# A change to a kernel

A Trainium2 kernel in raw Bass. Each change is traced through the code before it is run; then its result is given, and at the end why.

## The inputs

From the reference program:

~~~python
kernel_name = 'mk_xattn_seq_d2_seqx_r4_508bf0'
~~~

The reference program's inputs, by name, type and shape:

~~~text
x: float32 [2, 512, 256]
ctx_1024: float32 [2, 1024, 256]
L0_xattn_sa_wq: float32 [256, 256]
L0_xattn_sa_bq: float32 [256]
L0_xattn_sa_wk: float32 [256, 256]
L0_xattn_sa_bk: float32 [256]
L0_xattn_sa_wv: float32 [256, 256]
L0_xattn_sa_bv: float32 [256]
L0_xattn_sa_wo: float32 [256, 256]
L0_xattn_sa_bo: float32 [256]
L0_xattn_ca_wq: float32 [256, 256]
L0_xattn_ca_bq: float32 [256]
L0_xattn_ca_wk: float32 [256, 256]
L0_xattn_ca_bk: float32 [256]
L0_xattn_ca_wv: float32 [256, 256]
L0_xattn_ca_bv: float32 [256]
L0_xattn_ca_wo: float32 [256, 256]
L0_xattn_ca_bo: float32 [256]
L0_xattn_ln1_g: float32 [256]
L0_xattn_ln1_b: float32 [256]
L0_xattn_ln2_g: float32 [256]
L0_xattn_ln2_b: float32 [256]
L0_xattn_ln3_g: float32 [256]
L0_xattn_ln3_b: float32 [256]
L0_xattn_router_w: float32 [256, 8]
L0_xattn_router_b: float32 [8]
L0_xattn_e_w1: float32 [8, 256, 1024]
L0_xattn_e_b1: float32 [8, 1024]
L0_xattn_e_w2: float32 [8, 1024, 256]
L0_xattn_e_b2: float32 [8, 256]
L1_xattn_sa_wq: float32 [256, 256]
L1_xattn_sa_wk: float32 [256, 256]
L1_xattn_sa_wv: float32 [256, 256]
L1_xattn_sa_wo: float32 [256, 256]
L1_xattn_samlp_wg: float32 [256, 1024]
L1_xattn_samlp_wu: float32 [256, 1024]
L1_xattn_samlp_wd: float32 [1024, 256]
L1_xattn_ca_wq: float32 [256, 256]
L1_xattn_ca_wk: float32 [256, 256]
L1_xattn_ca_wv: float32 [256, 256]
L1_xattn_ca_wo: float32 [256, 256]
L1_xattn_camlp_wg: float32 [256, 1024]
L1_xattn_camlp_wu: float32 [256, 1024]
L1_xattn_camlp_wd: float32 [1024, 256]
~~~

## The kernel

This version passes the check below. Parts that the changes do not touch are left out, as marked.

~~~python
from contextlib import ExitStack
import numpy as np
from concourse import mybir
from concourse.bass import DynSlice, IndirectOffsetOnAxis
F32 = mybir.dt.float32
F32R = mybir.dt.float32r
BF16 = mybir.dt.bfloat16
U32 = mybir.dt.uint32
ALU = mybir.AluOpType
ACT = mybir.ActivationFunctionType
AX = mybir.AxisListType
P = 128
B, S, D = 2, 512, 256
SE = 1024
T = B * S
DC = D // P
TB = S // P
# ... lines 18 to 24 left out
SLOT = 256
SLOTS = (TOP * T + E * (SLOT - 1)) // SLOT
ST = SLOT // P
class Signal:
    def __init__(self, sem, known):
        self.sem, self.known, self.count, self.seen = sem, known, 0, {}
    def next(self, label=None, by=1):
        self.count += by
        if label is not None:
            self.seen[label] = self.count
        return self.sem, by
    def mark(self, label):
        self.seen[label] = self.count
    def when(self, label):
        return self.sem, (self.known[label] if self.known is not None else 1)
    def now(self):
        return self.sem, self.count
class Attention:
    def __init__(self, name, heads, nk, causal, group, layer):
        self.name, self.H, self.nk, self.causal, self.G = name, heads, nk, causal, group
        self.HD = D // heads
        self.scale = 1.0 / float(np.sqrt(self.HD))
        self.KT = nk // P
        self.layer = layer
        self.per_job = 2 if nk == S else 1
    def queries_from(self, kt):
        return kt * P if self.causal else 0
    def keys_to(self, qt):
        return (qt + 1) * P if self.causal else self.nk
ATTENTIONS = {
    "sa0": Attention("sa0", 16, S, True, 4, 0),
    "ca0": Attention("ca0", 16, SE, False, 4, 0),
    "sa1": Attention("sa1", 4, S, False, 2, 1),
# ... lines 58 to 64 stand in the diff
KEY_PARTS_R = ((0, 0, 0), (0, 0, 64), (1, 1, 0))
RING = (4, 6)
# ... lines 67 to 77 stand in the diff
    first_at += [len(first)] * 2
    units = [u + (i,) for i, u in enumerate(units)]
    out, at, held = [], 0, []
    for gi, (n, b, g) in enumerate(groups):
        a = ATTENTIONS[n]
        size = unit_at[gi + 1] - unit_at[gi]
        for i in range(unit_at[gi], unit_at[gi + 1]):
            part = (i + 1 - unit_at[gi]) / size
            want = first_at[gi + 1] + int(np.ceil(part * (first_at[gi + 2] - first_at[gi + 1]))) + lead
            while at < min(want, len(first)):
                out.append(first[at])
                at += 1
            out.append(("unit",) + units[i])
            held.append((i + LAG, 0, ("pv",) + units[i]))
            if a.layer and units[i][3] > 0:
                held.append((i + LAG, 1, ("sum",) + units[i]))
            if i + 1 == unit_at[gi + 1]:
                held.append((i + LAG, 2, ("evict", n, b, g)))
                held.append((i + 4, 3, ("norm", n, b, g)))
                if g == a.H // a.G - 1:
                    held.append((i + 8, 3, ("heads", n, b)))
                    held.append((i + 11, 3, ("proj", n, b)))
# ... lines 100 to 109 stand in the diff
            out += inserts.get(i, [])
    out += first[at:]
    out += [x[2] for x in sorted(held)]
    return groups, {u[-1]: u for u in units}, out
def split_steps(name, which, u):
    return [("split", name, which, u, c) for c in range(DC)]
def stack_steps(name, which, u):
    return [("stack", name, which, u, c) for c in range(DC)]
def schedule():
    inserts = {}
    def insert(at, *steps):
        inserts.setdefault(at, []).extend(steps)
    start = [("turn_x", 0)]
    for c in range(DC):
        start += [("split", "sa0", "k", 0, c), ("split", "sa0", "q", 0, c)]
        start += [("stack", "sa0", "k", 0, c), ("stack", "sa0", "q", 0, c)]
    start += [("load", "ctx"), ("load", "rows"), ("turn_x", 1), ("v", "sa0", 0)]
    for u in range(B * SE // S):
        insert(3 + 3 * u, ("turn_ctx", u))
    for c in range(DC):
        insert(16 + 4 * c, ("split", "sa0", "k", 1, c))
        insert(18 + 4 * c, ("split", "sa0", "q", 1, c), ("stack", "sa0", "k", 1, c), ("stack", "sa0", "q", 1, c))
    insert(24, ("load", "wca0"))
    insert(26, ("v", "sa0", 1))
    for i in range(8):
        u, c = i // DC, i % DC
        insert(40 + 6 * i, ("split", "ca0", "k", u, c))
        if u < 2:
            insert(43 + 6 * i, ("stack", "ca0", "k", u, c))
    for t in range(SLOTS):
        insert(104 + 4 * t, ("fill", t))
    insert(90, ("v", "ca0", 0))
    insert(98, ("v", "ca0", 1))
    insert(84, ("split", "ca0", "q", 0, 0), ("stack", "ca0", "q", 0, 0))
    insert(88, ("split", "ca0", "q", 0, 1), ("stack", "ca0", "q", 0, 1))
    insert(134, ("v", "ca0", 2), *stack_steps("ca0", "k", 2))
    insert(146, ("v", "ca0", 3), *stack_steps("ca0", "k", 3))
    insert(158, ("split", "ca0", "q", 1, 0), ("stack", "ca0", "q", 1, 0))
    insert(162, ("split", "ca0", "q", 1, 1), ("stack", "ca0", "q", 1, 1))
    insert(160, ("load", "wsa1"))
    parts = {"A": segment(["sa0", "ca0"], inserts, 6)}
    inserts = {}
    for i, step in enumerate(split_steps("sa1", "k", 1) + split_steps("sa1", "q", 1)):
        insert(i, step)
    insert(6, ("v", "sa1", 1))
    insert(8, ("load", "mlp_sa1"))
# ... lines 156 to 166 stand in the diff
        steps += split_steps("ca1", "q", u)
    steps += [("v", "ca1", u) for u in range(B * SE // S)]
    steps += parts["C"][2] + [("mlp", "ca1"), ("out",)]
    return steps, parts
STEPS, PARTS = schedule()
GROUP_NO = {g: i for groups, _, _ in PARTS.values() for i, g in enumerate(groups)}
SEGMENT = {g[0]: part for part, (groups, _, _) in PARTS.items() for g in groups}
UNITS = {part: units for part, (_, units, _) in PARTS.items()}
LAST_UNIT = {u[0:3]: u for units in UNITS.values() for u in units.values()}
SPLITS = []
for _s in STEPS:
    if _s[0] == "split" and not (ATTENTIONS[_s[1]].layer):
        SPLITS.append(_s[1:])
    if _s[0] == "moe":
        SPLITS += [("ca1", "k", _v, _c) for _v in range(B * SE // S) for _c in range(DC)]
SPLIT_NO = {j: i for i, j in enumerate(SPLITS)}
def program(nc, io, known):
    ctx = ExitStack()
    signals = {}
    with ctx:
        place_of = {}
        def sb(name, shape, dt=F32):
            place_of[name] = -(-nc.sbuf_base // 32) * 32
            return ctx.enter_context(nc.sbuf_tensor(name, shape, dt))
# ... lines 191 to 202 left out
        xT = sb("xT", [P, DC, T])
        xtok = sb("xtok", [P, NT, D])
        ctxT = sb("ctxT", [P, DC, B * SE])
        wset = [sb(f"wset{i}", [P, 4, DC, D]) for i in range(2)]
        arena = sb("arena", [P, 49152], BF16)
        vx = sb("vx", [P, 16 * 272 + 16])
        oT = sb("oT", [P, DC, S])
        parts_f = sb("parts_f", [P, 2, 2, S])
        probs = sb("probs", [P, 4, S])
        sums = sb("sums", [P, S])
        rest = sb("rest", [P, S])
        otok = sb("otok", [P, TB, D])
        negmax = sb("negmax", [P, 2, TB, 4])
# ... lines 216 to 221 stand in the diff
        den_sum = rows[:, 0:2 * S].rearrange("p (j t) -> p j t", j=2)
        prob_bufs = [probs[:, i, :] for i in range(4)] + [rows[:, (2 + i) * S:(3 + i) * S] for i in range(2)]
        stats = sb("stats", [P, TB, 6])
        mv = sb("mv", [P, TB, 2])
        var = sb("var", [P, TB])
        negmean = sb("negmean", [P, TB])
        offset = sb("offset", [P, TB])
        rstd = sb("rstd", [P, TB])
        rw = sb("rw", [P, DC, E])
        rb = sb("rb", [P, E])
# ... lines 232 to 257 left out
        b2 = table(D, D)[0:E]
# ... lines 259 to 263 left out
        ctx_in = arena_f[:, 8192:8192 + 16 * D].rearrange("p (t d) -> p t d", t=16)
# ... lines 265 to 277 left out
        back = arena_f[:, 19456:19456 + TOP * NT * D].rearrange("p (k t d) -> p k t d", k=TOP, t=NT)
        b1S = [arena_f[:, 23552 + 8 * i:23552 + 8 * (i + 1)] for i in range(2)]
        def mlp_weight(name, i):
            at = (8192 if name == "sa1" else 16384) + 2048 * i
# ... lines 282 to 296 left out
        def v_tile(a, b, kt):
            if a.name == "sa0":
                return 8 + b * TB + kt
            return b * a.KT + kt
        def v_head(a, tile, h):
            if a.layer:
                return vx[:, tile * D + h * 64:tile * D + h * 64 + 64]
# ... lines 304 to 315 left out
        a_full = signal("a_full")
# ... lines 317 to 319 left out
        a_free = signal("a_free")
        vec = signal("vec")
        b_free = signal("b_free")
        act_done = signal("act_done")
        pool_done = signal("pool_done")
# ... lines 325 to 342 left out
        def a_slot(key):
            return a_bank[a_turn.get(key, 0)]
        def b_slot(key):
            return b_bank[b_turn.get(key, 0)]
        def before(name, b, g, k=1):
# ... lines 348 to 354 left out
        def _(pe):
# ... lines 356 to 366 left out
            def once(signal_name, sig, label):
                if (signal_name, label) not in waited:
                    waited.add((signal_name, label))
                    pe.wait_ge(*sig.when(label))
            def turn(key, tiles):
# ... lines 372 to 419 left out
            def score_passes(a, b, h, queries, keys, with_shift):
# ... lines 421 to 423 left out
                rows = 99 if with_shift else 96
                return [(q_stack(a, b)[0:rows, h, queries], k_stack(a, b)[0:rows, h, keys])]
            def maxima(step):
                _, name, b, h, qt = step
# ... lines 428 to 431 left out
                if a.layer:
                    once("a_free", a_free, ("split", name, "q", b, h * a.HD // P))
                    if name == "sa1":
                        once("a_free", a_free, ("split", name, "k", b, h * a.HD // P))
                    once("pool_done", pool_done, ("rows", name, b))
                pair = take_a(step)
                nk = a.keys_to(qt)
                for hh in range(a.per_job):
                    for k0 in range(0, nk, 512):
# ... lines 441 to 443 left out
                        for i, (q, k) in enumerate(ps):
# ... lines 445 to 451 left out
            def shift_turn(step):
                _, name, b, g = step
# ... lines 454 to 460 left out
            def unit(step):
                _, name, b, g, kt, j, n = step
# ... lines 463 to 471 left out
                for i, (q, k) in enumerate(ps):
# ... lines 473 to 477 left out
            def product(step):
                _, name, b, g, kt, j, n = step
# ... lines 480 to 482 left out
                if kt == 0 and j == 0:
                    if before(name, b, g, 2):
                        pe.wait_ge(*act_done.when(("evict",) + before(name, b, g, 2)))
# ... lines 486 to 492 left out
            def norm_turn(step):
                _, name, b, g = step
                a = ATTENTIONS[name]
                pair = take_a(step)
                pe.wait_ge(*act_done.when(("evict",) + step[1:]))
# ... lines 498 to 505 left out
                    mm = pe.transpose(pair[:, qt * P:(qt + 1) * P], sums[:, qt * P:(qt + 1) * P], ident[:, :])
                mm.then_inc(*a_full.next(step))
            def heads_turn(step):
                _, name, b = step
                a = ATTENTIONS[name]
                pe.wait_ge(*a_free.when(("norm", name, b, a.H // a.G - 1)))
                turn(step, [otok[:, t, :] for t in range(TB)])
            def output_projection(step):
                _, name, b = step
                pe.wait_ge(*a_free.when(("heads", name, b)))
                w = wset[ATT_NO[name] % 2][:, 3]
# ... lines 517 to 526 stand in the diff
                    once("a_free", a_free, ("turn", "ca0", b))
                pair = take_a(("router",))
                for t in range(NT):
                    for c in range(DC):
                        mm = pe.matmul(pair[:, t * E:(t + 1) * E], xT[:, c, t * P:(t + 1) * P], rw[:, c, :],
                                       start=(c == 0), stop=(c == DC - 1))
                mm.then_inc(*a_full.next(("router",)))
                def slot_turn(s):
                    pair = take_a(("xs", s))
                    pe.wait_ge(*slot_in[s % 2].when(s))
# ... lines 537 to 550 left out
                def slot_result(s):
# ... lines 552 to 554 left out
                    for t in range(ST):
                        for f in range(FC):
                            mm = pe.matmul(pair[:, t * D:(t + 1) * D], hS[s % 2][:, f, t * P:(t + 1) * P],
                                           w2[s % 2][:, f, :], start=(f == 0), stop=(f == FC - 1))
                    mm.then_inc(*a_full.next(("eo", s)))
                def ranks():
                    pair = take_a(("rank",))
                    pe.wait_ge(*vec.when("chosen"))
                    for t in range(NT):
                        pe.matmul(pair[:, (t + 1) * E:(NT + 1) * E], onesb[:, :],
                                  chosenb[:, t, :].unsqueeze(1).to_broadcast([P, NT - t, E]),
# ... lines 566 to 568 left out
                def share_of_b2():
# ... lines 570 to 575 left out
                    for b in range(B):
                        pair = take_a(("b2", b))
                        for t in range(TB):
                            at = (b * TB + t) * P
                            mm = pe.matmul(pair[:, t * D:(t + 1) * D], combT[:, at:at + P], b2[:, :],
# ... lines 581 to 595 left out
            def mlp(name):
# ... lines 597 to 600 left out
                for hf in range(B):
                    pe.wait_ge(*a_free.when(("proj", name, hf)))
                    for f in range(FC):
                        bank = take_b(("g", name, hf, f))
                        for c in range(DC):
                            mm = pe.matmul(bank[:, :], wg[:, c, f * P:(f + 1) * P], xT[:, c, hf * S:(hf + 1) * S],
# ... lines 607 to 632 left out
            for step in STEPS:
# ... lines 634 to 641 left out
                elif kind == "v":
                    _, name, u = step
# ... lines 644 to 668 left out
        def _(dve):
            def copy_T(key, dst):
                dve.wait_ge(*a_full.when(key))
                dve.tensor_copy(dst, a_slot(key)[:, :].rearrange("p (c t) -> p c t", c=DC))\
                   .then_inc(*a_free.next(key))
            def split_in_place(name, which, u, c):
                a = ATTENTIONS[name]
                key = ("split", name, which, u, c)
                dve.wait_ge(*act_done.when(key))
# ... lines 678 to 686 left out
            def split(name, which, u, c):
# ... lines 688 to 690 left out
                dve.wait_ge(*act_done.when(("high", i)))
# ... lines 692 to 694 left out
                else:
                    bias = biasT[name[:2] + "_b" + which]
                    part = parts[:, i % 2]
                    dve.wait_ge(*vec.now())
                    if name == "ca0" and SPLITS[i - 1][0] == "ca0":
                        dve.wait_ge(*pool_done.when(("split", i - 1)))
# ... lines 701 to 705 left out
                    dve.wait_ge(*a_free.now())
                    dve.tensor_copy(part[:, 1, :], rest[:, :]).then_inc(*vec.next())
                    dve.wait_ge(*vec.now())
                    dve.tensor_tensor(part[:, 2, :], rest[:, :], part[:, 1, :], ALU.subtract)\
                       .then_inc(*vec.next(("split", i)))
            def values(name, u):
                a = ATTENTIONS[name]
                key = ("v", name, u)
                dve.wait_ge(*a_full.when(key))
                pair = a_slot(key)
                if a.layer == 0:
                    dve.wait_ge(*load["bias" if name == "sa0" else "rows"].when("all"))
                    for t in range(TB):
                        tile = v_tile(a, u * S // a.nk, u % (a.nk // S) * TB + t)
                        dst = vx[:, tile * 272:tile * 272 + 272].rearrange("p (h d) -> p h d", d=17)[:, :, 0:16]
                        ins = dve.tensor_tensor(dst, pair[:, t * D:(t + 1) * D].rearrange("p (h d) -> p h d", d=16),
                                                row[name[:2] + "_bv"].rearrange("p (h d) -> p h d", d=16),
                                                ALU.add)
                        ins.then_inc(*(a_free.next(key) if t == TB - 1 else vec.next()))
                else:
                    at = u * TB * D
                    dve.tensor_copy(vx[:, at:at + TB * D], pair[:, :]).then_inc(*a_free.next(key))
            def maxima(step):
                _, name, b, h, qt = step
# ... lines 730 to 738 left out
            def shift_parts(step):
                _, name, b, g = step
# ... lines 741 to 744 left out
                rows = a_slot(step)[0:a.G, 0:S]
                if a.layer:
                    dve.tensor_copy(shift_r[0:a.G, 0, :], rows).then_inc(*vec.next())
                    dve.wait_ge(*vec.now())
                    dve.tensor_tensor(shift_r[0:a.G, 1, :], rows, shift_r[0:a.G, 0, :].bitcast(F32), ALU.subtract)\
# ... lines 750 to 752 left out
                dve.tensor_copy(out[:, 0, :], rows).then_inc(*vec.next())
                dve.wait_ge(*vec.now())
                dve.tensor_tensor(sh, rows, out[:, 0, :], ALU.subtract).then_inc(*a_free.next(step))
                dve.wait_ge(*a_free.now())
                dve.tensor_copy(out[:, 1, :], sh).then_inc(*vec.next())
                dve.wait_ge(*vec.now())
                dve.tensor_tensor(out[:, 2, :], sh, out[:, 1, :], ALU.subtract)\
                   .then_inc(*vec.next(step))
            def denominators(step):
                _, name, b, g, kt, j, n = step
                a = ATTENTIONS[name]
                dve.wait_ge(*b_free.when(("unit", SEGMENT[name], n)))
                if kt == 1:
                    if before(name, b, g):
                        dve.wait_ge(*a_full.when(("norm",) + before(name, b, g)))
# ... lines 768 to 771 left out
                dve.tensor_tensor(den_sum[:, j, :], so_far, prob_bufs[n % RING[1]], ALU.add)\
# ... lines 773 to 776 left out
            def normalise(step):
                _, name, b, g = step
                a = ATTENTIONS[name]
                dve.wait_ge(*a_full.when(step))
                pair = a_slot(step)
# ... lines 782 to 788 left out
                if before(name, b, g):
                    dve.wait_ge(*a_free.when(("norm",) + before(name, b, g)))
                dve.reciprocal(rden[:, :, 0:a.G], den).then_inc(*vec.next())
                dve.wait_ge(*vec.now())
                w = a.G * a.HD
                dst = otok[:, :, g * w:(g + 1) * w].rearrange("p t (h d) -> p t h d", d=a.HD)
                for t in range(TB):
                    r = rden[:, t, 0:a.G].unsqueeze(2).to_broadcast([P, a.G, a.HD])
                    ins = dve.tensor_tensor(dst[:, t], o[:, t], r, ALU.mult)
                    ins.then_inc(*(a_free.next(step) if t == TB - 1 else vec.next()))
            def residual(step):
                _, name, b = step
                dve.wait_ge(*a_full.when(step))
                pair = a_slot(step)
                if ATTENTIONS[name].layer:
                    x = xT[:, :, b * S:(b + 1) * S]
# ... lines 805 to 809 left out
                dve.tensor_tensor(x, y, x, ALU.add).then_inc(*a_free.next(step))
            def statistics(name, b):
                for t in range(TB):
                    dve.bn_stats(stats[:, t, :], xtok[:, b * TB + t, :]).then_inc(*vec.next())
                dve.wait_ge(*vec.now())
                for t in range(TB):
                    dve.bn_aggr(mv[:, t, :], stats[:, t, :]).then_inc(*vec.next())
                dve.wait_ge(*vec.now())
                if stats_done:
                    dve.wait_ge(*pool_done.when(("rstd",) + stats_done[-1]))
                stats_done.append((name, b))
# ... lines 821 to 834 stand in the diff
                    dve.wait_ge(*vec.now())
                key = ("router",)
                dve.wait_ge(*a_full.when(key))
                dve.tensor_tensor(lg[:, :, :], a_slot(key)[:, 0:NT * E].rearrange("p (t e) -> p t e", e=E),
                                  rb[:, :].unsqueeze(1).to_broadcast([P, NT, E]), ALU.add)\
                   .then_inc(*a_free.next(key))
                dve.wait_ge(*a_free.now())
                dve.wait_ge(*pool_done.when("router_constants"))
                link(dve.tensor_reduce(small[:, 0, :], lg[:, :, :], AX.X, ALU.max))
                dve.tensor_tensor(lg[:, :, :], lg[:, :, :], small[:, 0, :].unsqueeze(2).to_broadcast([P, NT, E]),
                                  ALU.subtract).then_inc(*vec.next("logits"))
                dve.wait_ge(*act_done.when("router_exp"))
                link(dve.tensor_reduce(small[:, 1, :], lg[:, :, :], AX.X, ALU.add))
                link(dve.reciprocal(small[:, 2, :], small[:, 1, :]))
                link(dve.tensor_tensor(lg[:, :, :], lg[:, :, :], small[:, 2, :].unsqueeze(2).to_broadcast([P, NT, E]),
                                       ALU.mult))
                for t in range(NT):
                    dve.max(best[:, t, :], lg[:, t, :]).then_inc(*vec.next())
                dve.wait_ge(*vec.now())
# ... lines 854 to 857 left out
                dve.wait_ge(*vec.now())
                link(dve.tensor_copy(bestf[:, :, :], besti[:, :, :]))
                dve.wait_ge(*act_done.when("gap_exp"))
                link(dve.tensor_scalar(small[:, 4, :], small[:, 3, :], 1.0, None, ALU.add))
                link(dve.reciprocal(small[:, 4, :], small[:, 4, :]))
                link(dve.tensor_tensor(small[:, 5, :], small[:, 3, :], small[:, 4, :], ALU.mult))
                for k in range(TOP):
                    dve.tensor_tensor(chosen[:, k], expert_no[:, :].unsqueeze(1).to_broadcast([P, NT, E]),
                                      bestf[:, :, k].unsqueeze(2).to_broadcast([P, NT, E]), ALU.is_equal)\
                       .then_inc(*vec.next())
                dve.wait_ge(*vec.now())
                dve.tensor_tensor(chosenb[:, :, :], chosen[:, 0], chosen[:, 1], ALU.add).then_inc(*vec.next("chosen"))
                link(dve.tensor_tensor(comb[:, :, :], chosen[:, 0], small[:, 4, :].unsqueeze(2).to_broadcast([P, NT, E]),
                                       ALU.mult))
                link(dve.tensor_tensor(place[:, :, :], chosen[:, 1], small[:, 5, :].unsqueeze(2).to_broadcast([P, NT, E]),
                                       ALU.mult))
                dve.tensor_tensor(comb[:, :, :], comb[:, :, :], place[:, :, :], ALU.add).then_inc(*vec.next("comb"))
                dve.memset(ends[:, :, :], 0.0).then_inc(*vec.next())
                dve.wait_ge(*a_full.when(("rank",)))
                dve.tensor_copy(rank[:, :, :], a_slot(("rank",))[:, 0:(NT + 1) * E].rearrange("p (t e) -> p t e", e=E))\
                   .then_inc(*a_free.next(("rank",)))
                dve.wait_ge(*a_free.now())
                dve.wait_ge(*vec.now())
                need = ends[:, 0, 4:4 + E]
                link(dve.tensor_scalar(need, rank[:, NT, :], 0.0, None, ALU.is_gt))
                for k in range(1, T // SLOT):
                    link(dve.scalar_tensor_tensor(out=need, in0=rank[:, NT, :], scalar=float(k * SLOT), in1=need,
                                                  op0=ALU.is_gt, op1=ALU.add))
                for i, by in enumerate((1, 2, 4)):
                    link(dve.tensor_tensor(ends[:, i + 1, 4:4 + E], ends[:, i, 4:4 + E],
                                           ends[:, i, 4 - by:4 - by + E], ALU.add))
                link(dve.tensor_tensor(past[:, :, :], ends[0:1, 3, 4:4 + E].unsqueeze(1).to_broadcast([1, SLOTS, E]),
                                       slot_no[:, :].unsqueeze(2).to_broadcast([1, SLOTS, E]), ALU.is_le))
                link(dve.tensor_reduce(slot_ef[:, :], past[:, :, :], AX.X, ALU.add))
                link(dve.tensor_scalar(slot_ef[:, :], slot_ef[:, :], float(E - 1), None, ALU.min))
                dve.tensor_copy(slot_e[:, :], slot_ef[:, :]).then_inc(*vec.next("slot_e"))
                dve.wait_ge(*vec.now())
                link(dve.scalar_tensor_tensor(out=rank[:, 0:NT, :], in0=ends[:, 3, 3:3 + E].unsqueeze(1).to_broadcast([P, NT, E]),
                                              scalar=float(SLOT), in1=rank[:, 0:NT, :], op0=ALU.mult, op1=ALU.add))
                for k in range(TOP):
                    link(dve.tensor_tensor(place[:, :, :], chosen[:, k], rank[:, 0:NT, :], ALU.mult))
                    link(dve.tensor_reduce(placed[:, k, :], place[:, :, :], AX.X, ALU.add))
                dve.tensor_copy(place_no[:, :, :], placed[:, :, :]).then_inc(*vec.next("places"))
                for u in range(B * SE // S):
                    for c in range(DC):
                        split("ca1", "k", u, c)
                dve.wait_ge(*a_full.when(("combT",)))
                dve.tensor_copy(combT[:, :], a_slot(("combT",))[0:E, :]).then_inc(*a_free.next(("combT",)))
                for b in range(B):
# ... lines 907 to 911 left out
                    dve.tensor_tensor(x, a_slot(key)[:, :].rearrange("p (t d) -> p t d", t=TB), x, ALU.add)\
                       .then_inc(*a_free.next(key))
                def slot_turned(s):
                    dve.wait_ge(*a_full.when(("xs", s)))
                    dve.tensor_copy(xST[s % 2], a_slot(("xs", s))[:, 0:DC * SLOT].rearrange("p (c t) -> p c t", c=DC))\
                       .then_inc(*a_free.next(("xs", s)))
                slot_turned(0)
                for s in range(SLOTS):
# ... lines 920 to 925 left out
                    dve.tensor_copy(yS[s % 2], a_slot(key)[:, 0:ST * D].rearrange("p (t d) -> p t d", t=ST))\
                       .then_inc(*a_free.next(key))
            def combine(b):
                dve.wait_ge(*back_in[b].when("all"))
                for k in range(TOP):
                    for t in range(b * TB, (b + 1) * TB):
                        x = xtok[:, t, :]
                        dve.scalar_tensor_tensor(out=x, in0=back[:, k, t, :], scalar=small[:, 4 + k, t:t + 1], in1=x,
                                                 op0=ALU.mult, op1=ALU.add).then_inc(*vec.next(("combined", b)))
                    dve.wait_ge(*vec.now())
            def mlp(name):
                for hf in range(B):
                    for f in range(FC):
# ... lines 939 to 941 left out
                        dve.tensor_tensor(hT[hf][:, f, :], a_slot(key)[:, 0:S], gate[:, f % 2, :], ALU.mult)\
                           .then_inc(*a_free.next(key))
                for hf in range(B):
                    key = ("down", name, hf)
                    dve.wait_ge(*a_full.when(key))
                    x = xT[:, :, hf * S:(hf + 1) * S]
                    dve.tensor_tensor(x, a_slot(key)[:, :].rearrange("p (c t) -> p c t", c=DC), x, ALU.add)\
                       .then_inc(*a_free.next(key))
            dve.wait_ge(*pool_done.when("constants"))
            for step in STEPS:
                kind = step[0]
                if kind == "turn_x":
                    copy_T(step, xT[:, :, step[1] * S:(step[1] + 1) * S])
                elif kind == "split":
                    (split_in_place if ATTENTIONS[step[1]].layer else split)(*step[1:])
                elif kind == "v":
                    values(*step[1:])
# ... lines 959 to 961 left out
                    shift_parts(step)
                elif kind == "sum":
                    denominators(step)
                elif kind == "norm":
                    normalise(step)
                elif kind == "heads":
                    copy_T(step, oT[:, :, :])
                elif kind == "proj":
                    residual(step)
                elif kind == "stats":
# ... lines 972 to 981 stand in the diff
                    combine(step[1])
                elif kind == "mlp":
                    dve.wait_ge(*a_free.now())
                    mlp(step[1])
                    dve.wait_ge(*a_free.now())
                elif kind == "out":
                    for b in range(B):
                        key = ("out", b)
                        dve.wait_ge(*a_full.when(key))
                        dve.tensor_copy(xtok[:, b * TB:(b + 1) * TB, :],
                                        a_slot(key)[:, :].rearrange("p (t d) -> p t d", t=TB))\
                           .then_inc(*a_free.next(key))
        @block.scalar
        def _(act):
            def high_part(name, which, u, c):
                key = ("split", name, which, u, c)
# ... lines 998 to 1001 left out
                if ATTENTIONS[name].layer:
                    act.activation(parts_r[:, i % 2, 0, :], a_slot(key)[:, 0:S], ACT.Identity)\
                       .then_inc(*act_done.next(("high", i)))
                else:
                    if i == 0:
                        act.wait_ge(*load["bias"].when("all"))
                    act.activation(parts[:, i % 2, 0, :], a_slot(key)[:, 0:S], ACT.Identity,
                                   bias=biasT[name[:2] + "_b" + which][:, c:c + 1])\
                       .then_inc(*act_done.next(("high", i)))
            def high_in_place(name, which, u, c):
                a = ATTENTIONS[name]
                key = ("split", name, which, u, c)
                act.wait_ge(*a_full.when(key))
                for h in range(DC * c, DC * c + 2):
# ... lines 1016 to 1020 left out
                    for place in places:
                        act.activation(place, a_slot(key)[at:at + 64, 0:S], ACT.Identity)\
                           .then_inc(*act_done.next(key))
            def exp(step):
                _, name, b, g, kt, j, n = step
# ... lines 1026 to 1037 left out
            def centre(step):
                _, name, b = step
                act.wait_ge(*pool_done.when(("rstd", name, b)))
                for t in range(TB):
                    x = xtok[:, b * TB + t, :]
                    act.activation(x, x, ACT.Identity, scale=rstd[:, t:t + 1], bias=offset[:, t:t + 1])\
                       .then_inc(*act_done.next(step))
            def evict(step):
                _, name, b, g = step
                a = ATTENTIONS[name]
                act.wait_ge(*pv_done.when((SEGMENT[name], LAST_UNIT[name, b, g][-1])))
                if before(name, b, g):
                    act.wait_ge(*a_full.when(("norm",) + before(name, b, g)))
                act.activation(sums[:, :], o_bank[GROUP_NO[name, b, g] % 2][:, :], ACT.Identity)\
                   .then_inc(*act_done.next(step))
            def experts_step():
                act.wait_ge(*vec.when("logits"))
                act.activation(lg[:, :, :], lg[:, :, :], ACT.Exp).then_inc(*act_done.next("router_exp"))
                act.wait_ge(*vec.when("gap"))
                act.activation(small[:, 3, :], small[:, 3, :], ACT.Exp).then_inc(*act_done.next("gap_exp"))
# ... lines 1058 to 1060 left out
                for s in range(SLOTS):
                    act.wait_ge(*b1_load[s % 2].when(s))
                    for f in range(FC):
# ... lines 1064 to 1067 left out
                        act.activation(hS[s % 2][:, f, :], b_slot(key)[:, 0:SLOT], ACT.Gelu,
                                       bias=b1S[s % 2][:, f:f + 1]).then_inc(*b_free.next(key))
# ... lines 1070 to 1078 left out
            for step in STEPS:
# ... lines 1080 to 1086 left out
                elif kind == "split":
# ... lines 1088 to 1092 left out
                elif kind == "centre":
                    centre(step)
                elif kind == "moe":
# ... lines 1096 to 1099 left out
        def _(pool):
# ... lines 1101 to 1107 left out
            pool.wait_ge(*pool_done.now())
# ... lines 1109 to 1117 left out
            pool.wait_ge(*pool_done.now())
# ... lines 1119 to 1122 left out
            def add_bo(name, b):
                pool.wait_ge(*pool_done.now())
                x = xtok[:, b * TB:(b + 1) * TB, :]
                pool.tensor_tensor(x, x, row[name[:2] + "_bo"].unsqueeze(1).to_broadcast([P, TB, D]), ALU.add)\
                    .then_inc(*pool_done.next(("bo", name, b)))
            pool.wait_ge(*pool_done.now())
            pool.memset(arena[96:99, 32768:49152], 1.0).then_inc(*pool_done.next(("shift_ones", "sa0")))
            pool.wait_ge(*load["bias"].when("all"))
            for b in range(B):
                pool.wait_ge(*a_full.when(("turn_x", b)))
                add_bo("sa0", b)
            pool.wait_ge(*b_full.when(("ctx", B * SE // S - 1, DC - 1)))
            pool.wait_ge(*pool_done.now())
            pool.memset(arena[96:99, 16384:32768], 1.0).then_inc(*pool_done.next(("shift_ones", "ca0")))
            def power(name, b):
                pool.wait_ge(*pool_done.now())
                pool.wait_ge(*vec.when(("stats", name, b)))
                if centred:
                    pool.wait_ge(*act_done.when(("centre",) + centred[-1]))
                centred.append((name, b))
                pool.tensor_tensor(rstd[:, :], var[:, :], minus_half[:, :], ALU.pow).then_inc(*pool_done.next())
                pool.wait_ge(*pool_done.now())
                pool.tensor_tensor(offset[:, :], negmean[:, :], rstd[:, :], ALU.mult)\
# ... lines 1146 to 1152 stand in the diff
                    pool.tensor_tensor(x, x, row[LN_OF[name] + kind].unsqueeze(1).to_broadcast([P, TB, D]), op)\
                        .then_inc(*pool_done.next(("ln", name, b)))
            def lower_parts(name, which, u, c):
                i = SPLIT_NO[name, which, u, c]
                part = parts[:, i % 2]
                pool.wait_ge(*pool_done.now())
                pool.wait_ge(*a_free.when(("split", name, which, u, c)))
                pool.tensor_copy(part[:, 1, :], rest[:, :]).then_inc(*pool_done.next())
                pool.wait_ge(*pool_done.now())
                pool.tensor_tensor(part[:, 2, :], rest[:, :], part[:, 1, :], ALU.subtract)\
                    .then_inc(*pool_done.next(("split", i)))
            def shift_rows(name, b):
                a = ATTENTIONS[name]
                for value, at, n in ((1.0, {"sa1": 18432 + b * 4096, "ca1": 20480 - b * 8192}[name], a.H * a.nk),
                                     (0.0, 2048 + b * 4096, a.H * S)):
                    pool.wait_ge(*pool_done.now())
                    pool.memset(arena_r[64:66, at:at + n].bitcast(F32), value)\
                        .then_inc(*pool_done.next(("rows", name, b)))
# ... lines 1171 to 1177 left out
                for s in range(SLOTS - 2, SLOTS):
                    pool.wait_ge(*slot_out[s % 2].when(s))
                for t in range(NT):
                    for k in range(TOP):
                        pool.indirect_dma_start(back[:, k, t, :], None, computed,
                                                IndirectOffsetOnAxis(ap=place_no[:, k, t:t + 1], axis=0))\
                            .then_inc(*back_in[t // TB].next("all", 16))
            for step in STEPS:
                kind = step[0]
                if kind == "stats":
# ... lines 1188 to 1200 stand in the diff
                    pool.wait_ge(*a_full.when(("down", "sa1", B - 1)))
                    for b in range(B):
                        shift_rows("ca1", b)
        @block.sync
        def _(sp):
            L0 = "L0_xattn_"
            def as_words(x):
                return x[:, :, :].bitcast(F32) if x.dtype == F32R else x
            def loads(name, pairs):
                for dst, src in pairs:
                    sp.dma_start(dst, src).then_inc(*load[name].next("all", 16))
            def weights(name):
                pre = "L%s_xattn_%s_w" % (name[2], name[:2])
                i = ATT_NO[name]
                loads("w" + name, [(wset[i % 2][:, n], io[pre + c].rearrange("(c p) n -> p c n", p=P))
                                   for n, c in enumerate("qkvo")])
            def mlp_weights(name):
                pre = "L1_xattn_" + name[:2] + "mlp_w"
                loads("mlp_" + name, [
                    (mlp_weight(name, 0).rearrange("p (c f) -> p c f", c=DC),
                     io[pre + "g"].rearrange("(c p) f -> p c f", p=P)),
                    (mlp_weight(name, 1).rearrange("p (c f) -> p c f", c=DC),
                     io[pre + "u"].rearrange("(c p) f -> p c f", p=P)),
                    (mlp_weight(name, 2).rearrange("p (c n) -> p c n", c=FC),
                     io[pre + "d"].rearrange("(f p) n -> p f n", p=P))])
            def store_parts(name, which, u, c):
                i = SPLIT_NO[name, which, u, c]
                cols = (slice(None), slice(c * P, (c + 1) * P), slice(u * S, (u + 1) * S))
                if ATTENTIONS[name].layer:
                    sp.wait_ge(*a_free.when(("split", name, which, u, c)))
                    scr, src = scratch_kr, as_words(parts_r[:, i % 2])
                else:
                    sp.wait_ge(*(pool_done if name == "ca0" else vec).when(("split", i)))
# ... lines 1234 to 1238 left out
            def stack(name, which, u, c):
                a = ATTENTIONS[name]
                if name == "ca0" and which == "q":
                    sp.wait_ge(*last_unit("sa0", u))
                elif name == "ca0" and u == 0:
                    sp.wait_ge(*pool_done.when(("shift_ones", "ca0")))
                elif name == "ca0" and u == 2:
                    sp.wait_ge(*last_unit("sa0", B - 1))
                elif name == "ca1" and which == "k" and u == 0:
                    sp.wait_ge(*last_unit("sa1", B - 1))
                elif name == "ca1" and which == "k" and u == 2:
                    sp.wait_ge(*a_full.when(("down", "sa1", B - 1)))
# ... lines 1251 to 1257 left out
                else:
                    scr = (scratch_q if which == "q" else scratch_k)[ATT_NO[name]]
                    places = [(part, 0, r * 16) for r, part in enumerate(QUERY_PARTS if which == "q" else KEY_PARTS)]
# ... lines 1261 to 1264 left out
            def shift_store(step):
                _, name, b, g = step
                a = ATTENTIONS[name]
                if a.layer:
                    sp.wait_ge(*a_free.when(step))
                    rows, first, src = as_words(q_stack(a, b, 1)), 64, as_words(shift_r)
                else:
                    sp.wait_ge(*vec.when(step))
                    rows, first, src = q_stack(a, b), 96, shiftb
                for r in range(2 if a.layer else 3):
                    sp.dma_start(rows[first + r:first + r + 1, g * a.G:(g + 1) * a.G, :], src[0:a.G, r, :])\
                      .then_inc(*shift_in[GROUP_NO[name, b, g] % 2].next((name, b, g), 16))
            def experts_step():
# ... lines 1278 to 1281 left out
                def first_weights(s):
# ... lines 1283 to 1287 left out
                    sp.dma_start(w1[s % 2], io[L0 + "e_w1"][DynSlice(e, 1)].rearrange("e (c p) f -> p (e c) f", p=P))\
# ... lines 1289 to 1291 left out
                def second_weights(s):
                    if s >= 2:
                        sp.wait_ge(*a_full.when(("eo", s - 2)))
                    sp.dma_start(w2[s % 2], io[L0 + "e_w2"][DynSlice(experts[s], 1)]
# ... lines 1296 to 1321 left out
            loads("x0", [(xtok[:, 0:TB, :], io["x"][0].rearrange("(t p) d -> p t d", p=P))])
            weights("sa0")
            with nc.allow_non_contiguous_dma(reason="biases onto the partitions, a few kilobytes"):
                loads("bias", [(biasT[n][:, :], io[L0 + n].rearrange("(c p) -> p c", p=P)) for n in biasT])
            loads("bias", [(row[n], io[L0 + n].partition_broadcast(P)) for n in ("sa_bv", "sa_bo")])
            loads("x1", [(xtok[:, TB:NT, :], io["x"][1].rearrange("(t p) d -> p t d", p=P))])
            for step in STEPS:
                kind = step[0]
                if kind == "split":
                    if not ATTENTIONS[step[1]].layer:
                        store_parts(*step[1:])
                elif kind == "fill":
                    rows = slice(step[1] * SLOT, (step[1] + 1) * SLOT)
                    tokens = io["ctx_1024"].rearrange("b s d -> (b s) d")
                    sp.dma_start(sent[rows, :], tokens[0:SLOT, :]).then_inc(*filled.next("all", 16))
                elif step == ("load", "ctx"):
                    loads("ctx", [(ctx_in[:, b * 8:(b + 1) * 8, :],
                                   io["ctx_1024"][b].rearrange("(t p) d -> p t d", p=P)) for b in range(B)])
                elif step == ("load", "rows"):
                    loads("rows", [(row[n], io[L0 + n].partition_broadcast(P)) for n in row_names[2:]]
# ... lines 1342 to 1347 stand in the diff
                elif kind == "stack":
                    stack(*step[1:])
                elif kind == "shift":
                    shift_store(step)
                elif step == ("load", "wsa1"):
                    sp.wait_ge(*a_free.when(("proj", "sa0", B - 1)))
                    weights("sa1")
                elif step == ("load", "wca1"):
                    sp.wait_ge(*a_free.when(("proj", "ca0", B - 1)))
                    weights("ca1")
                    loads("b2", [(b2[:, :], io[L0 + "e_b2"])])
                elif step == ("load", "mlp_sa1"):
                    mlp_weights("sa1")
# ... lines 1361 to 1363 left out
                elif kind == "moe":
                    experts_step()
                elif kind == "out":
                    for b in range(B):
                        sp.wait_ge(*a_free.when(("out", b)))
                        sp.dma_start(io["out"][b].rearrange("(t p) d -> p t d", p=P),
                                     xtok[:, b * TB:(b + 1) * TB, :]).then_inc(*stored.next("out", 16))
            sp.wait_ge(*stored.now())
    seen = {n: s.seen for n, s in signals.items()}
    seen["_a_turn"] = {k: i % 2 for i, k in enumerate(a_keys)}
    seen["_b_turn"] = {k: i % 2 for i, k in enumerate(b_keys)}
    return seen
def kernel(**inputs):
# ... lines 1377 to 1381 left out
    def build(known):
        nc = _bacc.Bacc("TRN2", target_bir_lowering=False, num_devices=1)
        io = {name[3:]: nc.dram_tensor(name, a.shape, _mybir.dt.from_np(a.dtype), kind="ExternalInput").ap()
              for name, a in arrays.items()}
        io["out"] = nc.dram_tensor("out", (B, S, D), F32, kind="ExternalOutput").ap()
        return nc, program(nc, io, known)
    _, known = build(None)
    nc, _ = build(known)
    r = _run(nc, [arrays], core_ids=[0])
    return r.results[0]["out"]
~~~

## The check

Each version is built for the chip and then run in the instruction-level simulator with its race detector on. The run must end, and the outputs must be finite and agree with the reference within bounds. A version can fail by a data race, a semaphore race, a deadlock, NaN or inf, wrong values, a read of memory that it has not written, or a refusal by the build. The simulator fills memory that was never written with NaN and refuses most reads of bytes that still belong to an earlier tile.

## Change 1, to the kernel above

~~~diff
--- before.py
+++ after.py
@@ -58,7 +58,7 @@
     "ca1": Attention("ca1", 4, SE, False, 2, 1),
 }
 LN_OF = {"sa0": "ln1", "ca0": "ln2", "moe": "ln3"}
-GAIN_BY_POOL = (("sa0", 1), ("ca0", 0))
+GAIN_BY_POOL = (("sa0", 0), ("sa0", 1), ("ca0", 0))
 ATT_NO = {n: i for i, n in enumerate(ATTENTIONS)}
 QUERY_PARTS = (0, 0, 1, 1, 0, 2)
 KEY_PARTS = (0, 1, 0, 1, 2, 0)
@@ -67,11 +67,15 @@
 LAG = 2
 def segment(names, inserts, lead):
     groups = [(n, b, g) for n in names for b in range(B) for g in range(ATTENTIONS[n].H // ATTENTIONS[n].G)]
-    first, first_at, units, unit_at = [], [0], [], [0]
+    first, first_at, units, unit_at, groups_done = [], [0], [], [0], []
     for n, b, g in groups:
         a = ATTENTIONS[n]
         hs = range(g * a.G, (g + 1) * a.G, a.per_job)
         first += [("max", n, b, h, qt) for h in hs for qt in range(TB)] + [("shift", n, b, g)]
+        if len(groups_done) > 0:
+            at = first_at[-1] - 1
+            first[at], first[at + 1] = first[at + 1], first[at]
+        groups_done.append(g)
         units += [(n, b, g, kt, j) for kt in range(a.KT) for j in range(a.G)]
         first_at.append(len(first))
         unit_at.append(len(units))
@@ -100,10 +104,8 @@
                     if a.layer == 0:
                         held.append((i + 12, 3, ("stats", n, b)))
                         held.append((i + 14, 3, ("centre", n, b)))
-                        if (n, b) not in GAIN_BY_POOL:
-                            held.append((i + 16, 3, ("gain", n, b)))
-                            held.append((i + 18, 3, ("bias", n, b)))
-                        held.append((i + (26 if (n, b) in GAIN_BY_POOL else 20), 3, ("turn", n, b)))
+                        held.append((i + 17, 3, ("turn", n, b)))
+                        held.append((i + 18, 4, ("gain", n, b)))
             for x in sorted(x for x in held if x[0] <= i):
                 out.append(x[2])
             held = [x for x in held if x[0] > i]
@@ -156,11 +158,9 @@
     parts["B"] = segment(["sa1"], inserts, 3)
     parts["C"] = segment(["ca1"], {36: [("load", "mlp_ca1")]}, 5)
     steps = start + parts["A"][2] + [("load", "wca1"), ("moe",)]
-    def norm(b):
-        return [(kind, "moe", b) for kind in ("centre", "gain", "bias")]
-    steps += [("combine", 0), ("stats", "moe", 0)] + norm(0) + [("combine", 1), ("stats", "moe", 1)]
-    steps += [("turn", "moe", 0)] + split_steps("sa1", "k", 0) + norm(1) + split_steps("sa1", "q", 0)
-    steps += [("v", "sa1", 0), ("turn", "moe", 1)]
+    steps += [("combine", 0), ("stats", "moe", 0), ("centre", "moe", 0), ("combine", 1)]
+    steps += [("turn", "moe", 0), ("stats", "moe", 1)] + split_steps("sa1", "k", 0)
+    steps += [("centre", "moe", 1)] + split_steps("sa1", "q", 0) + [("turn", "moe", 1), ("v", "sa1", 0)]
     steps += parts["B"][2] + stack_steps("ca1", "k", 0) + stack_steps("ca1", "k", 1) + [("mlp", "sa1")]
     steps += stack_steps("ca1", "k", 2) + stack_steps("ca1", "k", 3)
     for u in range(B):
@@ -216,6 +216,7 @@
         shift_room = sb("shift_room", [4, 5 * S // 2])
         rden = sb("rden", [P, TB, 4])
         biasT = {n: sb(f"biasT_{n}", [P, DC]) for n in ("sa_bq", "sa_bk", "ca_bq", "ca_bk")}
+        gainT = {ln: sb(f"gainT_{ln}", [P, 2, DC]) for ln in LN_OF.values()}
         row_names = ("sa_bv", "sa_bo", "ca_bv", "ca_bo", "ln1_g", "ln1_b", "ln2_g", "ln2_b", "ln3_g", "ln3_b")
         rows = sb("rows", [P, len(row_names) * D])
         row = {n: rows[:, i * D:(i + 1) * D] for i, n in enumerate(row_names)}
@@ -517,10 +518,7 @@
                 (project_T if ATTENTIONS[name].layer else project_tok)(step, w, oT, 0)
             def turn_normalised(step):
                 _, name, b = step
-                if (name, b) in GAIN_BY_POOL:
-                    pe.wait_ge(*pool_done.when(("ln", name, b)))
-                else:
-                    pe.wait_ge(*vec.when(("bias", name, b)))
+                pe.wait_ge(*act_done.when(("centre", name, b)))
                 turn(step, tokens_of(b))
             def experts_step():
                 for b in range(B):
@@ -821,14 +819,19 @@
                 dve.tensor_scalar(var[:, :], mv[:, :, 1], EPS, None, ALU.add).then_inc(*vec.next())
                 dve.tensor_scalar(negmean[:, :], mv[:, :, 0], -1.0, None, ALU.mult)\
                    .then_inc(*vec.next(("stats", name, b)))
-            def gain_or_bias(kind, name, b):
+            def turned(step):
+                _, name, b = step
+                dve.wait_ge(*a_full.when(step))
+                for c in range(DC):
+                    dve.tensor_scalar(xT[:, c, b * S:(b + 1) * S], a_slot(step)[:, c * S:(c + 1) * S],
+                                      gainT[LN_OF[name]][:, 0, c:c + 1], gainT[LN_OF[name]][:, 1, c:c + 1],
+                                      ALU.mult, ALU.add).then_inc(*(a_free.next(step) if c == DC - 1 else vec.next()))
+            def gain_and_bias(name, b):
                 x = xtok[:, b * TB:(b + 1) * TB, :]
-                r = row[LN_OF[name] + "_" + kind[0]].unsqueeze(1).to_broadcast([P, TB, D])
-                if kind == "gain":
-                    dve.wait_ge(*act_done.when(("centre", name, b)))
-                else:
-                    dve.wait_ge(*vec.when(("gain", name, b)))
-                dve.tensor_tensor(x, x, r, ALU.mult if kind == "gain" else ALU.add).then_inc(*vec.next((kind, name, b)))
+                for kind, op in (("_g", ALU.mult), ("_b", ALU.add)):
+                    dve.wait_ge(*vec.now())
+                    dve.tensor_tensor(x, x, row[LN_OF[name] + kind].unsqueeze(1).to_broadcast([P, TB, D]), op)\
+                       .then_inc(*vec.next(("gain", name, b)))
             def experts_step():
                 def link(ins):
                     ins.then_inc(*vec.next())
@@ -972,10 +975,10 @@
                     if step[1] != "moe":
                         dve.wait_ge(*a_free.when(("proj",) + step[1:]))
                     statistics(*step[1:])
-                elif kind in ("gain", "bias"):
-                    gain_or_bias(*step)
+                elif kind == "gain" and step[1:] not in GAIN_BY_POOL:
+                    gain_and_bias(*step[1:])
                 elif kind == "turn":
-                    copy_T(step, xT[:, :, step[2] * S:(step[2] + 1) * S])
+                    turned(step)
                 elif kind == "moe":
                     experts_step()
                 elif kind == "combine":
@@ -1146,7 +1149,7 @@
                     .then_inc(*pool_done.next(("rstd", name, b)))
             centred = []
             def gain_and_bias(name, b):
-                pool.wait_ge(*act_done.when(("centre", name, b)))
+                pool.wait_ge(*a_full.when(("turn", name, b)))
                 x = xtok[:, b * TB:(b + 1) * TB, :]
                 for kind, op in (("_g", ALU.mult), ("_b", ALU.add)):
                     pool.wait_ge(*pool_done.now())
@@ -1188,13 +1191,12 @@
                     power(*step[1:])
                     if step[1] == "moe":
                         shift_rows("sa1", step[2])
-                elif kind == "centre" and step[1:] in GAIN_BY_POOL:
+                elif kind == "gain" and step[1:] in GAIN_BY_POOL:
                     gain_and_bias(*step[1:])
+                    if step[1] == "sa0":
+                        add_bo("ca0", step[2])
                 elif kind == "split" and step[1] == "ca0":
                     lower_parts(*step[1:])
-                elif kind == "turn" and step[1] == "sa0":
-                    pool.wait_ge(*a_full.when(step))
-                    add_bo("ca0", step[2])
                 elif kind == "moe":
                     experts_step()
                 elif kind == "mlp" and step[1] == "sa1":
@@ -1342,6 +1344,8 @@
                           + [(rb[:, :], io[L0 + "router_b"].partition_broadcast(P)),
                              (rw[:, :, :], io[L0 + "router_w"].rearrange("(c p) n -> p c n", p=P))])
                     with nc.allow_non_contiguous_dma(reason="biases onto the partitions, a few kilobytes"):
+                        loads("rows", [(gainT[ln][:, i, :], io[L0 + ln + x].rearrange("(c p) -> p c", p=P))
+                                       for ln in gainT for i, x in enumerate(("_g", "_b"))])
                         loads("rows", [(b1T[:, :, :], io[L0 + "e_b1"].rearrange("e (f p) -> p e f", p=P))])
                 elif step == ("load", "wca0"):
                     weights("ca0")
~~~

### Trace

1. The hunks in order.
 - `GAIN_BY_POOL` gains ("sa0", 0).
 - `segment` swaps the last entry of the previous group (its shift) with the first entry of the next group (its first max).
 - Layer-0 timing: turn at i+17, a single gain step at i+18, and the bias step is gone.
 - The tail around "moe": norm steps become centre only; turn, stats, split and v are reordered.
 - SBUF: `gainT`, three tiles of [128, 2, 2] F32.
 - PE `turn_normalised` waits on `act_done` centre.
 - DVE: `turned` applies gain and bias while copying PSUM to `xT`; `gain_and_bias` works on `xtok`.
 - DVE dispatch follows the new steps.
 - Pool `gain_and_bias` waits on `a_full` turn. Pool dispatch moves to "gain", with `add_bo` after it.
 - SP: six more "rows" loads into `gainT`.

2. Layer-0 timing. sa0 has 4 groups per batch of 4*4=16 units, so batch 0 ends at unit 63. Its turn comes at 80 and gain at 81. `insert(84, ("split", "ca0", "q", 0, 0), ...)` follows the turn. Batch 1 ends at 127, its turn comes at 144, and the q splits are at 158 and 162. Both close.

3. Who orders `xtok` now? PE turns the centred `xtok` after `act_done` centre. Pool and DVE change it in place only after `a_full` of that turn (DVE through `turned`). So neither writes before PE has read. For ("ca0", 0), is Pool's write ordered before the expert stage? Pool's next `power("ca0", 1)` begins with `pool.wait_ge(*pool_done.now())`. Its rstd then feeds centre, turn and the router, so everything after the router follows the gain. For ("ca0", 1), DVE's gain increments `vec` before "places" does. The ca0 bias `bo` is added after the gain in Pool order, with a wait on `pool_done.now()`. Closed.

4. `turned`: the input is PSUM, the scalars are two [P,1] F32 operands of one dtype, and the output is SBUF. The Trainium skill's page on the Vector engine allows two pointer scalars when they share a dtype. Columns c*S to (c+1)*S match the old "(c t)" view, and partition p of chunk c is feature c*128+p, as in the load "(c p) -> p c". Two writes are made and only the second increments `a_free`; the skill gives VectorE a strict FIFO, so the first is done before it.

5. Who writes `gainT` before the read at step 80? The "rows" load does. No wait on it is printed on DVE before `("v", "ca0", 0)` at 90. The old DVE gain at 79 read `row["ln1_g"]` from the same load, and any guard it had must be in omitted lines. The only wait removed there is centre, which `a_full` turn still implies. The deciding lines are left out, so no finding rests here. Space: three tiles of 16 bytes, at most 96 with 32-byte rounding. Growth is small and the total cannot be formed.

6. The moe tail. DVE runs combine 0, stats 0, combine 1, turned 0, stats 1, split k, split q, turned 1, v. ACT runs centre 0, split k, centre 1, split q. Pool's rstd for batch 1 needs stats 1 (before split k on DVE) and centre 0. PE runs turn 0, split k, split q, turn 1, v. No cycle shows. The splits write the sa1 key region only after the matmuls that follow turned 0, hence after combine 1 has read `back`. Closed.

7. The swap, segment A. Is each shift still emitted before its units? But for the last group, whose shift keeps its place, shift gi now sits at index `first_at[gi+1]`, and want at the first unit of gi is at least `first_at[gi+1] + 1 + lead`. Yes. Is the earlier max's input ready?
 - The first max of (sa0, 1, 0) moves to `first_at[4]-1`, emitted at unit 35. Its stacks are inserted by 22.
 - (ca0, 0, 0), 9 entries per sa0 group: want reaches it at unit 99. Its stacks are inserted by 88.
 - (ca0, 1, 0), 17 entries and 32 units per group: reached at unit 210. Its q stacks are inserted by 162.
 Segment A closes. `negmax` has a dimension of 2. Shift(g-1) still precedes the first max of g+1, so a parity use holds; the indexing itself is left out.

8. The swap, segment B: `segment(["sa1"], inserts, 3)`. sa1 has H=4, G=2, nk=512, so `per_job` is 2. Each group has one job of 4 max steps plus a shift, 5 entries. Units per group are 4*2=8. Thus `first_at` is 0, 5, 10, 15, 20, 20, 20. The swap for group 2, (sa1, 1, 0), has at = 10-1 = 9. Index 9 becomes ("max", "sa1", 1, 0, 0) and index 10 the shift of (sa1, 0, 1).
 Emission for gi=0 is `want = 5 + ceil(part*5) + 3`:
 - i=0: part 1/8, ceil(0.625)=1, want 9, so indices 0 to 8 go out; then unit 0; then insert 0, ("split","sa1","k",1,0).
 - i=1: part 2/8, ceil(1.25)=2, want 10, so index 9 goes out, before unit 1; then insert 1, ("split","sa1","k",1,1).
 - i=2: ceil(1.875)=2, want 10, nothing; unit 2; insert 2, ("split","sa1","q",1,0).
 - i=3: ceil(2.5)=3, want 11, index 10; insert 3, ("split","sa1","q",1,1).
 So the max of batch 1 stands ahead of the q split of batch 1, chunk 0. Before the change that max was at index 10, emitted at i=3, after insert 2.

9. Does PE wait for the split there? In `maxima`: `once("a_free", a_free, ("split", name, "q", b, h * a.HD // P))`, with h=0, HD=64, so chunk 0 and label ("split","sa1","q",1,0). No earlier max has that label, as batch 0 uses b=0, so `once` emits the wait. The label's value comes from the DVE, which handles the split in `split_in_place` after `dve.wait_ge(*act_done.when(key))`. ACT's `high_in_place` first does `act.wait_ge(*a_full.when(key))`. That `a_full` increment comes from PE's own projection for the split, two units later in PE's queue. PE waits on DVE, DVE on ACT (and already on `a_full` of the max), and ACT on PE.
 Can other increments of `a_free` satisfy the wait? Its value is DVE's count at the split step, which lies after the max's own step in DVE order, and DVE cannot pass the `a_full` of work PE has not issued. The wait is never met.

10. Segment C has no split inserts: all ca1 splits precede `parts["C"][2]`, so its swap meets no such wait.

11. Ranking: the wait in step 9 depends only on program order, so it stops every schedule. The `gainT` load guard and the `negmax` indexing stay open only through omitted lines. The earlier segment and the expert stage trace cleanly. The forecast is that PE blocks early in segment B, at the first max of sa1 batch 1, and the run ends in a deadlock.

Verdict before the run: it deadlocks (chance of passing: 4 in 100).

### Result

The version deadlocked.

~~~text
DeadlockException: Deadlock detected!
simulate(): machine quiescent with 22 timeline(s) still parked — deadlock:
  core 0 I-10101: parked on SemWait { wait: SyncWait { sync_type: semaphore, id: 104, ant_name: Some("a_free"), wait_mode: sem_ge_imm, wait_value: Some(328), wait_reg: None }, receive_overhead_ns: 0 }
  core 0 I-3907: parked on SemWait { wait: SyncWait { sync_type: semaphore, id: 104, ant_name: Some("a_free"), wait_mode: sem_ge_imm, wait_value: Some(327), wait_reg: None }, receive_overhead_ns: 12 }
  core 0 I-6364: parked on SemWait { wait: SyncWait { sync_type: semaphore, id: 100, ant_name: Some("a_full"), wait_mode: sem_ge_imm, wait_value: Some(325), wait_reg: None }, receive_overhead_ns: 7 }
  core 0 I-8560: parked on SemWait { wait: SyncWait { sync_type: semaphore, id: 101, ant_name: Some("b_full"), wait_mode: sem_ge_imm, wait_value: Some(514), wait_reg: None }, receive_overhead_ns: 8 }
[cut]
~~~

## Trying a fix

Step 9 found it. The tensor engine's wait for `("split","sa1","q",1,0)` is likely `a_free` 327, and `a_full` 325 likely the first sa1 batch-1 max it holds back; 328 fits the next shift. The list is cut. Lead 2 must delay that max past insert 2.

~~~diff
--- before.py
+++ after.py
@@ -156,5 +156,5 @@
     insert(6, ("v", "sa1", 1))
     insert(8, ("load", "mlp_sa1"))
-    parts["B"] = segment(["sa1"], inserts, 3)
+    parts["B"] = segment(["sa1"], inserts, 2)
     parts["C"] = segment(["ca1"], {36: [("load", "mlp_ca1")]}, 5)
     steps = start + parts["A"][2] + [("load", "wca1"), ("moe",)]
~~~

With lead 2, want is 8, 9, 9, 10 for i=0 to 3, so index 9 goes out before unit 3, after insert 2. Shift (sa1,0,1), index 10, follows at i=5, before its unit 8 and the load at 8. Chunk 1's first max stays later than insert 3. The swap and split order remain, and no space is added. Left-out waits and faults hidden behind the deadlock are the remaining risk, judged small. Chance of passing: 86 in 100.

The patched version passed the check.

The run confirms that with `lead` 2 the patched version ends and passes; it was not run on a chip. The patch cures the fault by issuing the max after the split it needs, with no wait added or loosened. It gives up one entry of lead throughout segment B, and the batch 1 max goes out before unit 3, where it stood before the change. The try places the shift of (sa1,0,1) one unit late: at i=4 `want` is 5 + ceil(3.125) + 2 = 11, so index 10 goes out before unit 4, not at i=5, and still ahead of unit 8. The message's counts were matched to steps with "likely", through left-out lines.

## Why change 1 failed

The rule comes from the code: a wait cannot be met by work queued behind it on the same in-order engine. Before the change, index 10 gave the max an emission point after the q split, so nothing but `want` and the insert positions protected these lines. A chip would hang too, though not run: the Trainium skill's page on debugging hangs lists unsatisfiable semaphore waits.

The trace in hindsight. The trace's forecast of a deadlock was right, and steps 8 and 9 decided it; the `want` values 9, 10, 10, 11 recount correctly. In step 9 DVE is likely parked on the `a_full` of the max itself, which that step also mentions, before it reaches the split.

Step 4 rests "so the first is done before it" on the strict FIFO queue that the skill states for VectorE, and the increment on the second write does cover the first. The patched version leaves `turned` alone and passed in the simulator.

Steps 5 and 7 left the guard on `gainT` and the indexing of `negmax` open because of left-out lines. The patched version's run met no fault there. Step 9 took PE's `a_full` increment for the split from left-out lines.

To carry over. When a change moves an entry of a generated schedule earlier, recompute its emission point in every segment that the generator serves and compare it with each inserted producer on the same in-order queue that it waits for, directly or through other engines.
